# A change to a kernel

A Trainium2 kernel in raw Bass. Each change is traced through the code before it is run; then its result is given, and at the end why.

## The inputs

From the reference program:

~~~python
kernel_name = 'mk_conv_attn_hybrid_d2_conv_nchw256_58ef96'
~~~

The reference program's inputs, by name, type and shape:

~~~text
x: float32 [2, 256, 64, 64]
L0_conv_qw: float32 [64, 16, 3, 3]
L0_conv_kw: float32 [64, 16, 3, 3]
L0_conv_vw: float32 [64, 16, 3, 3]
L0_conv_c1w: float32 [64, 64, 1, 1]
L0_conv_c1b: float32 [64]
L0_conv_gnw: float32 [64]
L0_conv_gnb: float32 [64]
L1_attn_in_proj_w: float32 [2, 1024, 256]
L1_attn_conv_w: float32 [2, 512, 4]
L1_attn_conv_b: float32 [2, 512]
L1_attn_x_proj_w: float32 [2, 48, 512]
L1_attn_dt_proj_w: float32 [2, 512, 16]
L1_attn_dt_proj_b: float32 [2, 512]
L1_attn_A_log: float32 [2, 512, 16]
L1_attn_Dp: float32 [2, 512]
L1_attn_out_proj_w: float32 [2, 256, 512]
L1_attn_ln_g: float32 [256]
L1_attn_ln_b: float32 [256]
L1_attn_w1: float32 [512, 256]
L1_attn_b1: float32 [512]
L1_attn_w2: float32 [256, 512]
L1_attn_b2: float32 [256]
L1_ffn_gate_w: float32 [256, 8]
L1_ffn_gate_b: float32 [8]
L1_ffn_w1: float32 [8, 256, 1024]
L1_ffn_b1: float32 [8, 1024]
L1_ffn_w2: float32 [8, 1024, 256]
L1_ffn_b2: float32 [8, 256]
~~~

## The kernel

This version passes the check below. Parts that the changes do not touch are left out, as marked.

~~~python
import concourse.bass as bass
from concourse import mybir
from contextlib import ExitStack
F32 = mybir.dt.float32
BF16 = mybir.dt.bfloat16
U32 = mybir.dt.uint32
I32 = mybir.dt.int32
ALU = mybir.AluOpType
ACT = mybir.ActivationFunctionType
AX = mybir.AxisListType
ds = bass.ds
P = 128
B, C, IMG = 2, 256, 64
L = IMG * IMG
# ... lines 15 to 18 left out
CH = 512
# ... lines 20 to 25 left out
ONE = 1
def scratch(nc, name, shape, dt=F32):
    return nc.dram_tensor(name, shape, dt, kind="Internal").ap()
def stand(eng, sem):
    eng.sem_inc(sem, 1)
def phase_semaphores(nc, ctx, prefix):
    taken, counted_from_one = [], []
    def sem(name, first=ONE):
        taken.append(nc.alloc_semaphore(prefix + name))
        if first:
            counted_from_one.append(taken[-1])
        return taken[-1]
# ... lines 38 to 53 left out
def conv_phase(nc, ctx, ident, x, qw, kw, vw, c1w, c1b, gnw, gnb, q_split, k_split, v_split):
    def sb(name, shape, dt=F32):
        return ctx.enter_context(nc.sbuf_tensor(name, shape, dt))
    sem, start_semaphores = phase_semaphores(nc, ctx, "")
# ... lines 58 to 64 left out
    gated = sb("gated", [P, L])
# ... lines 66 to 87 left out
    stood = sem("conv_stood")
# ... lines 89 to 110 left out
    with nc.Block() as block:
# ... lines 112 to 124 left out
            def step(i, b, last_pair):
                if not last_pair:
                    pool.wait_ge(qres_ready, ONE + i + 1)
                    pool.wait_ge(q_stored, ONE + i * 48)
                    pool.tensor_copy(qp[1][:, :], resid[:, :]).then_inc(q2_ready, 1)
                    pool.wait_ge(q2_ready, ONE + i + 1)
                    pool.tensor_tensor(qp[2][:, :], resid[:, :], qp[1][:, :], ALU.subtract).then_inc(q3_ready, 1)
            pairs(pool, step)
        @block.sync
        def _(sp):
            def load(i):
                sp.dma_start(ximg[:, :], x[ds(i * P, P), :]).then_inc(x_loaded, 16)
# ... lines 137 to 280 left out
        def _(dve):
# ... lines 282 to 285 left out
            class Links:
                def __init__(s, turn):
                    s.turn, s.n = turn, 0
# ... lines 289 to 378 left out
def attention_phase(nc, ctx, ident, q_split, k_split, v_split, attn_out):
    def sb(name, shape, dt=F32):
        return ctx.enter_context(nc.sbuf_tensor(name, shape, dt))
    sem, start_semaphores = phase_semaphores(nc, ctx, "")
# ... lines 383 to 401 left out
    scale = 1.0 / 16.0
# ... lines 403 to 417 left out
    with nc.Block() as block:
        @block.sync
        def _(sp):
            def load(h, j):
                rows = ds(h * DH, DH)
                top, bottom = slice(0, DH), slice(DH, P)
                for dst, part, src in ((qa[j][top], 0, q_split), (qa[j][bottom], 1, q_split),
                                       (ka[j][top], 0, k_split), (ka[j][bottom], 0, k_split),
                                       (kb[j][top], 1, k_split), (kb[j][bottom], 1, k_split),
                                       (qb[j][top], 0, q_split), (qb[j][bottom], 2, q_split),
                                       (kc[j][top], 2, k_split), (kc[j][bottom], 0, k_split)):
                    sp.dma_start(dst, src[part, rows, :]).then_inc(loaded[j], 16)
                sp.dma_start(vv[j][:, :, :].rearrange("p t c -> p (t c)"), v_split[h]).then_inc(loaded[j], 16)
            def store(h, j):
                sp.wait_ge(o_ready, ONE + (h + 1) * QT + 1)
                sp.dma_start(attn_out[h], oh[:, j, :, :].rearrange("p t c -> p (t c)")).then_inc(o_stored, 16)
# ... lines 434 to 498 left out
            def step(g, t, u, before, after):
                if not before:
                    exps(g, u, 0)
                for k in range(TG):
                    his(g, k)
                    if k in EXPS_AT:
                        c = EXPS_AT.index(k) + 1
                        if c < EC:
                            exps(g, u, c)
                        elif after:
                            exps(g + 1, 1 - u, 0)
# ... lines 510 to 534 left out
                def step(g, t, u, before, after):
                    for k in range(TG):
                        if after:
                            for c in range(SC):
                                if SCORES_AT[c] == k:
                                    copies(g + 1, 1 - u, c)
                        if after and k == MAX_AT:
                            maximum(g + 1, 1 - u)
                        los(g, u, k)
                        if before and k == FINISH_AT:
                            finish(g - 1, t - 1, 1 - u)
                    if not after:
                        finish(g, t, u)
# ... lines 548 to 558 left out
def tokens_phase(nc, ctx, ident, x, attn_out, t1, u1):
    def sb(name, shape, dt=F32):
        return ctx.enter_context(nc.sbuf_tensor(name, shape, dt))
    sem, start_semaphores = phase_semaphores(nc, ctx, "")
# ... lines 563 to 574 left out
    n_ready, u_turned, u_ready, stood = (sem(f"tk_{n}") for n in ("n_ready", "u_turned", "u_ready", "stood"))
    stored = [sem(f"tk_stored{j}") for j in range(2)]
    N = B * NCH
# ... lines 578 to 583 left out
    with nc.Block() as block:
# ... lines 585 to 620 left out
        def _(act):
            def body(n, j, b, c):
# ... lines 623 to 629 left out
                act.activation(ut[:, j, :, :], ps_u[:, j, :, :], ACT.Copy).then_inc(u_ready, 1)
# ... lines 631 to 665 left out
def mamba_phase(nc, ctx, ident, w, u1, m_dirs):
    def sb(name, shape, dt=F32):
        return ctx.enter_context(nc.sbuf_tensor(name, shape, dt))
    sem, start_semaphores = phase_semaphores(nc, ctx, "mb_")
    N = B * NCH
    K = 4
    HK = K // 2
    S = 16
    R = 16
    BC = 2 * S
    W = CH + 3
    SLOTS = 2 * S
# ... lines 678 to 681 left out
    wout = sb("wout", [P, 2, K, C])
    cw, cb = sb("cw", [P, 2, K, 4]), sb("cb", [P, 2, K])
    cwd = sb("cwd", [P, 2, K, 4, P])
    dtb, dskip = sb("dtb", [P, 2, K]), sb("dskip", [P, 2, K])
# ... lines 686 to 689 left out
    xpre = sb("xpre", [P, K, W])
    halo = sb("halo", [P, 2, K, 3])
    xs = sb("xs", [P, 2, K, CH])
    zs = sb("zs", [P, K, CH])
    dt = sb("dt", [P, 2, K, CH])
    dtx = sb("dtx", [P, 2, K, CH])
    gt = sb("gt", [P, K, CH])
    xf = sb("xf", [P, CH])
    xbc = sb("xbc", [P, 2, CH], BF16)
    pick = sb("pick", [P, BC], BF16)
    bb = sb("bb", [P, S, CH])
    cc = sb("cc", [P, 2, CH])
# ... lines 702 to 707 stand in the diff
    ps_y = ctx.enter_context(nc.psum_tensor("mb_ps_y", [P, HK, CH], F32))
    win_loaded, w_loaded, consts, a_exp, a_neg, diag_ready = (sem(n) for n in ("win_loaded", "w_loaded", "consts", "a_exp", "a_neg", "diag_ready"))
    u_loaded = [sem(f"u_loaded{j}") for j in range(2)]
# ... lines 711 to 757 stand in the diff
        s = Step(0, 0, tail=False)
        s.k, s.nj, s.nn, s.scanning = -1, 0, 0, False
        s.table = {name: i for i, name in enumerate(BEGIN)}
# ... lines 761 to 769 stand in the diff
        begin(before())
        step(Step(0, 0, tail=False))
        step(Step(0, 1))
# ... lines 773 to 780 stand in the diff
    def bank(s, *name):
# ... lines 782 to 791 stand in the diff
        return slice(HK * h, HK * h + HK)
    start_semaphores()
    with nc.Block() as block:
        @block.sync
        def _(sp):
            def load(k, j, n):
                sp.dma_start(u[:, j, :, :].rearrange("p k l -> p (k l)"), u1[n if j == 0 else (N - 1) - n]).then_inc(u_loaded[j], 16)
            load(0, 0, 0)
# ... lines 800 to 802 left out
            for dst, src in ((wx[:, :, :, BC:2 * BC], w["x_proj_w"][:, :, :, R:].rearrange("j k p e -> p j k e")),
                             (wx[:, :, :, 2 * BC:3 * BC], w["x_proj_w"][:, :, :, R:].rearrange("j k p e -> p j k e")),
                             (wx[:, :, :, 3 * BC:P], w["x_proj_w"][:, :, :, R:].rearrange("j k p e -> p j k e")),
                             (wx[:, :, :, 0:R], w["x_proj_w"][:, :, :, 0:R].rearrange("j k p e -> p j k e")),
                             (wdt[:, :, :], w["dt_proj_w"].rearrange("j r d -> r j d")),
                             (wout[:, :, :, :], w["out_proj_w"].rearrange("j k p e -> p j k e")),
                             (cw[:, :, :, :], w["conv_w"].rearrange("j (k p) t -> p j k t", p=P)),
                             (amat[:, :, :, :], w["A_log"].rearrange("j (k p) s -> p j k s", p=P))):
                for j in range(2):
                    sp.dma_start(dst[:, j], src[:, j]).then_inc(w_loaded, 16)
                    n += 1
            sp.dma_start(win[:, 1], w["in_proj_w"][1].rearrange("k p e -> p k e")).then_inc(w_loaded, 16)
            n += 1
            for dst, src in ((cb, "conv_b"), (dtb, "dt_proj_b"), (dskip, "Dp")):
                for j in range(2):
                    for k in range(K):
# ... lines 819 to 878 stand in the diff
                    pe.matmul(ps_c[:, :], pick[:, row:row + 1].broadcast_to([P, P]), xbc[:, j, :], start=True, stop=True).then_inc(c_spread, 1)
            def accumulate(s, q):
                k, r = (s.k, q) if q >= 0 else (s.k - 1, q + SLOTS)
                if r in C_ON_DVE:
                    pe.wait_ge(hc_dve, ONE + k * len(C_ON_DVE) + C_ON_DVE.index(r) + 1)
                else:
                    pe.wait_ge(hc_pool, ONE + k * len(C_ON_POOL) + C_ON_POOL.index(r) + 1 + 2)
                if r % S == 0:
                    pe.wait_ge(y_ready, ONE + k * 2 + r // S)
# ... lines 888 to 936 stand in the diff
                        spread_c(s, q - C_LAG)
                    accumulate(s, q - SUM_LAG)
                out_proj(s, 0)
                out_proj(s, 1)
            pe.wait_ge(consts, ONE + N_CONSTS)
            pe.wait_ge(win_loaded, ONE + 16)
            run(pe, begin, step, end)
        @block.scalar
        def _(act):
            def data(j):
                return slice(3, W) if j == 0 else slice(0, CH)
# ... lines 948 to 967 stand in the diff
                if e == 0 and s.tail:
                    act.wait_ge(gated, ONE + s.k * 2)
                ps = take(s, "z", e)
                act.activation(zs[:, e, :], ps, ACT.Copy).then_inc(p_free, 1)
            def silus(s):
                if s.front:
                    act.wait_ge(p_free, taken(s, "conv", K - 1))
                    act.activation(xs[:, s.nj], xs[:, s.nj], ACT.Silu).then_inc(silu_x, 1)
                if s.scanning:
                    act.wait_ge(p_free, taken(s, "z", K - 1))
                    act.activation(zs[:, :, :], zs[:, :, :], ACT.Silu).then_inc(silu_z, 1)
                act.preload_act_table_set("natural_log_exp_and_others")
# ... lines 980 to 986 stand in the diff
                act.activation(xbc[2 * BC:P, s.nj, :], xf[2 * BC:P, :], ACT.Copy).then_inc(x_part2, 1)
            def dt_parts(s, k):
                if k == 0:
                    act.wait_ge(da_ready, ONE + (s.k * SLOTS * 2 if s.scanning else 0))
                    act.wait_ge(bx_done, ONE + (s.k * SLOTS if s.scanning else 0))
                ps = take(s, "dt", k)
                act.activation(dt[:, s.nj, k, :], ps, ACT.Relu, bias=dtb[:, s.nj, k:k + 1])
                act.activation(dtx[:, s.nj, k, :], ps, ACT.Abs, bias=dtb[:, s.nj, k:k + 1]).then_inc(p_free, 1)
            def soft(s, h):
                act.wait_ge(p_free, taken(s, "dt", HK * h + HK - 1))
# ... lines 997 to 1012 stand in the diff
                    act.wait_ge(dt_ready, ONE + k * 2 + r // S + 1)
                for kk in range(HK):
                    e = 2 * r + kk
                    act.wait_ge(scanned, ONE + k * SLOTS * 2 + exp_after(e) + 1 + 4)
                    blk = HK * (r // S) + kk
                    act.activation(ps_da[:, exp_bank(e), :], dt[:, j, blk, :], ACT.Exp,
                                   scale=amat[:, j, blk, r % S:r % S + 1]).then_inc(da_ready, 1)
            def save(s, q):
                j, k, r, n = (s.j, s.k, q, s.n + 1) if q >= 0 else (s.nj, s.k - 1, q + SLOTS, s.nn)
                act.wait_ge(scanned, ONE + (k * SLOTS + r + 2) * 2 + 4)
                stand(act, stood)
                end = CH - 1 if j == 0 else 0
                i = r % S
                act.activation(state[:, j, i:i + 2, half(r // S)], hh[:, r % RING:r % RING + 2, :, end],
                               ACT.Identity, scale=kept(n)).then_inc(saved, 1)
            def out_copy(s, h):
                if h == 0:
                    act.wait_ge(mo_stored, ONE + s.k * 16 - 16)
                ps = take(s, "out", h)
                act.activation(mo[:, 2 * h:2 * h + 2, :].rearrange("p t c -> p (t c)"), ps, ACT.Copy).then_inc(p_free, 1)
                if h == 1:
                    act.wait_ge(p_free, taken(s, "out", h))
                    act.sem_inc(out_copied, 2)
            def step(s):
                for q in range(SLOTS):
                    if q % 2 == 0 and (q or s.tail):
# ... lines 1039 to 1082 stand in the diff
                    dt_parts(s, e)
# ... lines 1084 to 1091 stand in the diff
                save(s, -2)
                out_copy(s, 0)
                out_copy(s, 1)
            act.wait_ge(consts, ONE + N_CONSTS)
            run(act, begin, step, end)
        @block.gpsimd
        def _(pool):
            pool.memset(keep[:, :], 1.0).then_inc(consts, 1)
# ... lines 1100 to 1103 left out
            pool.memset(halo[:], 0.0).then_inc(consts, 1)
            pool.memset(wx[:], 0.0).then_inc(consts, 1)
            pool.memset(pick[:, :], 0.0).then_inc(consts, 1)
            for q in range(3):
                pool.wait_ge(consts, ONE + 7 + q)
                pool.affine_select(out=pick[:, :], in_=pick[:, :], compare_op=ALU.not_equal, fill=1.0, base=-(q + 1) * BC,
                                   pattern=[[-1, BC]], channel_multiplier=1).then_inc(consts, 1)
            pool.wait_ge(consts, ONE + N_CONSTS - 1)
            pool.sem_inc(consts, 1)
            def input_part(s, q):
# ... lines 1114 to 1129 stand in the diff
                pool.wait_ge(p_free, taken(s, "xp", 0))
                pool.tensor_tensor(xf[2 * BC:P, :], xf[2 * BC:P, :], xbc[2 * BC:P, s.nj, :], ALU.subtract).then_inc(x_res, 1)
                pool.wait_ge(x_res, ONE + s.k + 2)
            def split(s):
                if s.scanning:
                    pool.wait_ge(bx_done, ONE + s.k * SLOTS + SPLIT_AT + B_AHEAD + 1)
                pool.wait_ge(x_part2, ONE + s.k + 2)
                pool.tensor_tensor(xbc[3 * BC:P, s.nj, :], xf[3 * BC:P, :], xbc[3 * BC:P, s.nj, :], ALU.subtract).then_inc(x_split, 1)
                pool.wait_ge(x_split, ONE + s.k + 2)
            def add_dt(s, j, k, h):
                pool.wait_ge(soft_done, ONE + k * 2 + h + 1)
                pool.tensor_tensor(dt[:, j, half(h)], dt[:, j, half(h)], dtx[:, j, half(h)], ALU.add).then_inc(dt_ready, 1)
            def weigh(s, j, k, h):
                pool.wait_ge(dt_ready, ONE + k * 2 + h + 1)
                pool.tensor_tensor(dtx[:, j, half(h)], dt[:, j, half(h)], xs[:, j, half(h)], ALU.mult).then_inc(dtx_ready, 1)
# ... lines 1145 to 1154 stand in the diff
                        input_part(s, q + B_AHEAD)
                    if q - C_LAG in C_ON_POOL:
                        output_part(s, q - C_LAG)
                    if q == DTADD_AT[1]:
                        add_dt(s, s.j, s.k, 1)
                    if q == DTX_AT[1]:
                        weigh(s, s.j, s.k, 1)
                    if q == GATE_AT[1] and s.tail:
                        gate(s, s.nj, s.k - 1, 1)
                    if q == GATE_AT[0]:
                        gate(s, s.j, s.k, 0)
                    if s.front:
                        if q == RES_AT:
                            residual(s)
                        if q == SPLIT_AT:
                            split(s)
                        if q == DTADD_AT[0]:
# ... lines 1172 to 1174 left out
            def begin(s):
                residual(s)
                split(s)
                add_dt(s, s.nj, s.k + 1, 0)
                weigh(s, s.nj, s.k + 1, 0)
                for q in range(B_AHEAD):
                    input_part(s, SLOTS + q)
# ... lines 1182 to 1185 left out
        def _(dve):
            def scans(s, q):
                if q == 0:
                    dve.wait_ge(saved, ONE + s.k * S)
                dve.wait_ge(bx_done, ONE + s.k * SLOTS + q + 1)
                for kk in range(HK):
                    e = 2 * q + kk
                    blk = HK * (q // S) + kk
                    dve.wait_ge(da_ready, ONE + s.k * SLOTS * 2 + e + 1)
                    h, a = hh[:, q % RING, kk, :], ps_da[:, exp_bank(e), :]
                    if s.j:
                        h, a = h[:, ::-1], a[:, ::-1]
                    dve.tensor_tensor_scan(h, a, h, state[:, s.j, q % S, blk:blk + 1], ALU.mult, ALU.add).then_inc(scanned, 1)
            def outputs(s, q):
                k, r = (s.k, q) if q >= 0 else (s.k - 1, q + SLOTS)
                if r in C_ON_DVE:
                    dve.wait_ge(saved, ONE + k * S + r // 2 + 1 + S)
                    dve.wait_ge(c_spread, ONE + k * len(C_ON_DVE) + C_ON_DVE.index(r) + 1)
                    dve.tensor_tensor(hh[:, r % RING], hh[:, r % RING], ps_c[:, :].unsqueeze(1).broadcast_to([P, HK, CH]),
# ... lines 1205 to 1213 stand in the diff
                for q in range(SLOTS):
                    if q == SKIP_AT[1] and s.tail:
                        skip(s, s.nj, s.k - 1, 1)
                    if q == SKIP_AT[0]:
                        skip(s, s.j, s.k, 0)
                    scans(s, q)
                    if q >= C_LAG or s.tail:
                        outputs(s, q - C_LAG)
            def begin(s):
                dve.wait_ge(w_loaded, ONE + 16 * N_MAMBA_W)
                for j in range(2):
                    for k in range(K):
                        for t in range(4):
                            last = dve.tensor_scalar(cwd[:, j, k, t, :], ident[:, :], cw[:, j, k, t:t + 1], None, ALU.mult)
                last.then_inc(diag_ready, 1)
                dve.wait_ge(a_exp, ONE + 1)
                dve.tensor_scalar(amat[:], amat[:], -1.0, None, ALU.mult).then_inc(a_neg, 1)
# ... lines 1231 to 1238 left out
def mlp_phase(nc, ctx, ident, w, t1, m_dirs, t2, xn, lg, xbuf):
    def sb(name, shape, dt=F32):
        return ctx.enter_context(nc.sbuf_tensor("ml_" + name, shape, dt))
    sem, start_semaphores = phase_semaphores(nc, ctx, "ml_")
    N = B * NCH
# ... lines 1244 to 1257 left out
    ps_y = ctx.enter_context(nc.psum_tensor("ml_ps_y", [P, 2, CH], F32))
# ... lines 1259 to 1265 left out
        sem(n) for n in ("m_ready", "skip_step", "skip_ready", "bn_step", "var_ready", "std_ready", "rstd_ready"))
    h_normed, x_normed, turned, turned_copied = (sem(n) for n in ("h_normed", "x_normed", "turned", "turned_copied"))
    f_ready, hid_ready, act_ready, y_ready, t2_ready = (sem(n) for n in ("f_ready", "hid_ready", "act_ready", "y_ready", "t2_ready"))
    l_ready, lg_ready, stood, m_copied = sem("l_ready"), sem("lg_ready"), sem("stood"), sem("m_copied")
    def run(eng, step):
        step(-1, 1, None)
        step(0, 0, None)
        step(1, 1, None)
        with eng.Fori(0, (N - 4) // 2) as h:
            step(h * 2 + 2, 0, h)
            step(h * 2 + 3, 1, h)
        step(N - 2, 0, None)
        step(N - 1, 1, None)
        step(N, 0, None)
# ... lines 1280 to 1285 left out
    def use(i, what):
        if isinstance(i, int) and i <= 0:
            return i + 1
        if isinstance(i, int) and i >= N - 1:
            return i + N - 1
        return i * 2 + (what == "c")
    start_semaphores()
    with nc.Block() as block:
# ... lines 1294 to 1348 left out
            def step(i, j, h):
                q = 1 - j
                if has(i, "a"):
                    pool.wait_ge(m_loaded[q], ONE + loads(i, j, h) * 32)
                    pool.tensor_tensor(min_[:, q], min_[:, q], bin_[:, q], ALU.add).then_inc(m_ready, 1)
                    pool.wait_ge(m_ready, ONE + i + 2)
                    pool.wait_ge(t_loaded[q], ONE + loads(i, j, h) * 16)
                    pool.tensor_tensor(tin[:, q], tin[:, q], min_[:, q], ALU.add).then_inc(skip_step, 1)
                    pool.wait_ge(skip_step, ONE + i + 2)
                    pool.tensor_tensor(tin[:, q], tin[:, q], b2[:, :].unsqueeze(1).broadcast_to([P, 4, C]), ALU.add).then_inc(skip_ready, 1)
# ... lines 1359 to 1435 left out
        def _(dve):
            def biased_logits(i):
                dve.wait_ge(l_ready, ONE + i)
                dst = lg[:, 4 * i - 4:4 * i, :] if isinstance(i, int) else lg[:, ds(i * 4 - 4, 4), :]
# ... lines 1440 to 1494 left out
def routing_phase(nc, ctx, lg, tri, slot, scat, weight):
    def sb(name, shape, dt=F32):
        return ctx.enter_context(nc.sbuf_tensor("rt_" + name, shape, dt))
    sem, start_semaphores = phase_semaphores(nc, ctx, "rt_")
    T, E = B * QT, EXPERTS
# ... lines 1500 to 1503 left out
    pos, kept, fslot, fscat = sb("pos", [P, T]), sb("kept", [P, T]), sb("fslot", [P, T]), sb("fscat", [P, T])
# ... lines 1505 to 1507 left out
        sem(n) for n in ("consts", "dve_step", "sh_ready", "ex_ready", "hot_ready", "counted", "done"))
# ... lines 1509 to 1566 left out
def experts_phase(nc, ctx, ident, w, xn, scat, xbuf, ybuf):
    def sb(name, shape, dt=F32):
        return ctx.enter_context(nc.sbuf_tensor("ex_" + name, shape, dt))
    sem, start_semaphores = phase_semaphores(nc, ctx, "ex_")
# ... lines 1571 to 1580 left out
    ps_y = ctx.enter_context(nc.psum_tensor("ex_ps_y", [P, 2, CH], F32))
    b1c, b2c = sb("b1c", [P, 2, FB]), sb("b2c", [P, 2, C])
    b_loaded, bias_ready = sem("b_loaded"), sem("bias_ready")
    w_loaded = [sem(f"w_loaded{j}") for j in range(2)]
    x_loaded = [sem(f"x_loaded{j}") for j in range(2)]
    turned, x_copied, h_ready, relued, y_ready, y_added, stood = (
        sem(n) for n in ("turned", "x_copied", "h_ready", "relued", "y_ready", "y_added", "stood"))
# ... lines 1588 to 1591 left out
    N = B * NCH
# ... lines 1593 to 1720 left out
def gather_phase(nc, ctx, ident, ybuf, slot, weight, t2, out):
    def sb(name, shape, dt=F32):
        return ctx.enter_context(nc.sbuf_tensor("ga_" + name, shape, dt))
    sem, _ = phase_semaphores(nc, ctx, "ga_")
    N = B * NCH
# ... lines 1726 to 1737 left out
        sem(n) for n in ("zeroed", "weighed", "masked", "chosen", "kept_step", "added", "turned", "copied"))
# ... lines 1739 to 1826 left out
def hybrid_kernel(nc, a, out):
# ... lines 1828 to 1832 left out
    with ExitStack() as whole:
# ... lines 1834 to 1859 left out
        lg, weight = (whole.enter_context(nc.sbuf_tensor(*v, F32)) for v in (("lg", [P, B * QT, EXPERTS]), ("weight", [P, B * QT])))
# ... lines 1861 to 1899 left out
~~~

## The check

Each version is built for the chip and then run in the instruction-level simulator with its race detector on. The run must end, and the outputs must be finite and agree with the reference within bounds. A version can fail by a data race, a semaphore race, a deadlock, NaN or inf, wrong values, a read of memory that it has not written, or a refusal by the build. The simulator fills memory that was never written with NaN and refuses most reads of bytes that still belong to an earlier tile. The race detector takes semaphore waits and drains, with what follows from them, as order. Queue order serves between TensorE's matmuls and transposes, except in the row-tile case below; on another engine it does not order a compute instruction's write after an earlier compute instruction's read, whatever the distance. It also counts as data races, when nothing orders them, two engines on one PSUM bank and 32-partition quadrant, reads included; two matmuls from different row tiles of one tiling mode into one bank and quadrant; and two Pool instructions in which different Q7 cores both read or both write the same 16 partitions, the cores being counted from each operand's start partition. A wait on an engine's compute instruction covers its earlier compute instructions. Most reads of SBUF or PSUM bytes last written under another tensor's name are refused, padding included.

## Change 1, to the kernel above

~~~diff
--- before.py
+++ after.py
@@ -702,6 +702,7 @@
     hh = sb("hh", [P, RING, HK, CH])
     state = sb("state", [P, 2, S, K])
     mo = sb("mo", [P, 4, C])
+    bcd = scratch(nc, "mb_bc", (2, BC, CH))
     ps_p = ctx.enter_context(nc.psum_tensor("mb_ps_p", [P, 2, CH], F32))
     ps_c = ctx.enter_context(nc.psum_tensor("mb_ps_c", [P, CH], F32))
     ps_da = ctx.enter_context(nc.psum_tensor("mb_ps_da", [P, 3, CH], F32))
@@ -711,47 +712,46 @@
     p_ready, p_free = sem("p_ready"), sem("p_free")
     halo_done, silu_x, silu_z = sem("halo_done"), sem("silu_x"), sem("silu_z")
     x_res, x_part2, x_split = sem("x_res"), sem("x_part2"), sem("x_split")
+    xp_taken, bc_stored, b_loaded, c_loaded = sem("xp_taken"), sem("bc_stored"), sem("b_loaded"), sem("c_loaded")
     soft_exp, soft_done, dt_ready, dtx_ready = (sem(n) for n in ("soft_exp", "soft_done", "dt_ready", "dtx_ready"))
     c_spread, da_ready, bx_done, scanned, saved, hc_dve, hc_pool, summed = (sem(n) for n in ("c_spread", "da_ready", "bx_done", "scanned", "saved", "hc_dve", "hc_pool", "summed"))
     y_ready, gated, mo_stored, stood, out_copied = (sem(n) for n in ("y_ready", "gated", "mo_stored", "stood", "out_copied"))
     B_AHEAD, C_LAG, SUM_LAG = 3, 2, 4
-    C_ON_POOL = (1, 5, 7, 9, 11, 13, 17, 20, 26)
+    C_ON_POOL = (5, 7, 9, 11, 13, 15, 17, 28)
     C_ON_DVE = tuple(q for q in range(SLOTS) if q not in C_ON_POOL)
-    B_SLOT = {**{q - 4: q for q in range(4, S)}, **{SLOTS - 4 + i: S + i for i in range(4)}}
-    X_AT, CONV_AT, Z_AT = (0, 1, 2, 3), (6, 9, 11, 14), (8, 10, 13, 15)
-    HALO_AT, SILU_AT, XP_AT, PART2_AT, DT_AT, SOFT_AT = 4, 17, 18, 21, (20, 20, 21, 21), (22, 23)
-    OUT_AT = (22, 26)
+    PE_CONV, PE_Z, PE_OUT, PE_XP = ((0, 1), (3, 4), (7, 8), (11, 12)), (6, 10, 13, 14), ((16, 17), (22, 23)), (18, 19)
+    PE_DT, PE_X = (20, 20, 21, 21), (25, 27, 28, 30)
+    ACT_CONV, ACT_Z, ACT_OUT, ACT_XP = (5, 5, 9, 13), (7, 11, 14, 15), (18, 24), 20
+    ACT_DT, ACT_X = (21, 21, 22, 22), (26, 28, 29, 31)
+    SILU_AT, PART2_AT, SOFT_AT = 16, 22, (22, 23)
     SKIP_AT = (20, 4)
-    RES_AT, SPLIT_AT, DTADD_AT, DTX_AT, GATE_AT = 20, 23, (24, 0), (26, 2), (30, 5)
+    RES_AT, SPLIT_AT, DTADD_AT, DTX_AT, GATE_AT = 21, 23, (24, 0), (26, 2), (27, 5)
     N_CONSTS = 11
-    def order(tail, front):
+    def order(tail, front, later):
         names = []
         for q in range(SLOTS):
-            if q in B_SLOT and (front or B_SLOT[q] < S):
-                names.append(("b", B_SLOT[q]))
-            if q - 1 in C_ON_POOL:
-                names.append(("c", q - 1))
-            names += [("x", e) for e in range(K) if front and X_AT[e] == q]
-            names += [("conv", e) for e in range(K) if front and CONV_AT[e] == q]
-            names += [("z", e) for e in range(K) if Z_AT[e] == q]
-            names += [("out", h) for h in range(2) if tail and OUT_AT[h] == q]
-            names += [("xp", 0)] if front and XP_AT == q else []
-            names += [("dt", e) for e in range(K) if front and DT_AT[e] == q]
+            names += [("conv", e) for e in range(K) if front and PE_CONV[e][0] == q]
+            names += [("z", e) for e in range(K) if PE_Z[e] == q]
+            names += [("out", h) for h in range(2) if tail and PE_OUT[h][0] == q]
+            names += [("xp", 0)] if front and PE_XP[0] == q else []
+            names += [("dt", e) for e in range(K) if front and PE_DT[e] == q]
+            names += [("x", e) for e in range(K) if later and PE_X[e] == q]
         return {name: i for i, name in enumerate(names)}
-    BEGIN = [("x", e) for e in range(K)] + [("conv", e) for e in range(K)] + [("xp", 0)] + [("dt", e) for e in range(K)] + [("b", S + i) for i in range(4)]
-    USES, FIRST_USES = len(order(True, True)), len(order(False, True))
+    BEGIN = ([("first", e) for e in range(K)] + [("conv", e) for e in range(K)] + [("x", e) for e in range(K)] +
+             [("xp", 0)] + [("dt", e) for e in range(K)])
+    USES, FIRST_USES = len(order(True, True, True)), len(order(False, True, True))
     def exp_bank(e):
         return 1 if e == 2 * SLOTS - 1 else e % 3
     def exp_after(e):
         earlier = [p for p in range(e) if exp_bank(p) == exp_bank(e)]
         return earlier[-1] if earlier else [p for p in range(2 * SLOTS) if exp_bank(p) == exp_bank(e)][-1] - 2 * SLOTS
     class Step:
-        def __init__(s, n, j, tail=True, front=True):
-            s.n, s.j, s.tail, s.front = n, j, tail, front
+        def __init__(s, n, j, tail=True, front=True, later=True):
+            s.n, s.j, s.tail, s.front, s.later = n, j, tail, front, later
             s.k = n * 2 + j
             s.nj, s.nn = 1 - j, n + j
             s.scanning = True
-            s.table = order(tail, front)
+            s.table = order(tail, front, later)
             s.use0 = len(BEGIN) + FIRST_USES - USES + s.k * USES if tail else len(BEGIN)
             s.parity = (len(BEGIN) + FIRST_USES - USES + j * USES if tail else len(BEGIN)) % 2
     def before():
@@ -761,9 +761,9 @@
         s.use0 = s.parity = 0
         return s
     def after():
-        s = Step(N, 0, front=False)
+        s = Step(N, 0, front=False, later=False)
         s.table = {("out", 0): 0, ("out", 1): 1}
-        s.use0 = len(BEGIN) + FIRST_USES - USES + 2 * N * USES - (USES - len(order(True, False)))
+        s.use0 = len(BEGIN) + FIRST_USES + (2 * N - 3) * USES + len(order(True, True, False)) + len(order(True, False, False))
         s.parity = s.use0 % 2
         return s
     def run(eng, begin, step, end):
@@ -773,8 +773,11 @@
         with eng.Fori(1, N - 1) as n:
             for j in range(2):
                 step(Step(n, j))
-        step(Step(N - 1, 0))
-        step(Step(N - 1, 1, front=False))
+        step(Step(N - 1, 0, later=False))
+        last = Step(N - 1, 1, front=False, later=False)
+        last.use0 -= USES - len(order(True, True, False))
+        last.parity = last.use0 % 2
+        step(last)
         end(after())
     def use(s, *name):
         return s.use0 + s.table[name]
@@ -782,10 +785,6 @@
         return ps_p[:, (s.parity + s.table[name]) % 2, :]
     def taken(s, *name):
         return ONE + use(s, *name) + 1 + 2
-    def b_taken(s, q):
-        return taken(s, "b", q - SLOTS + S if q >= SLOTS else q) if q >= 4 else ONE + s.use0 - 4 + q + 1 + 2
-    def cc_place(s, q):
-        return (s.j * len(C_ON_POOL) + C_ON_POOL.index(q)) % 2
     def kept(n):
         return keep[:, n:n + 1] if isinstance(n, int) else keep[:, ds(n, 1)]
     def half(h):
@@ -819,60 +818,89 @@
                         sp.dma_start(dst[:, j, k:k + 1], w[src][j, k * P:(k + 1) * P].unsqueeze(1)).then_inc(w_loaded, 16)
                         n += 1
             assert n == N_MAMBA_W
+            NPC = len(C_ON_POOL)
+            def load_c(k, j, r):
+                sp.wait_ge(hc_pool, ONE + k * NPC + r - 1 + 2)
+                stand(sp, stood)
+                sp.dma_start(cc[:, r % 2, :], bcd[j, S + C_ON_POOL[r] % S].partition_broadcast(P)).then_inc(c_loaded, 16)
+            def store_bc(k, j):
+                sp.wait_ge(xp_taken, ONE + k + 1)
+                stand(sp, stood)
+                sp.dma_start(bcd[j], xf[BC:2 * BC, :]).then_inc(bc_stored, 16)
+                sp.wait_ge(bc_stored, ONE + (k + 1) * 16)
+                stand(sp, stood)
+            def load_b(k, j, part, again=True):
+                if again:
+                    sp.wait_ge(bx_done, ONE + (k - 1) * SLOTS + S + 4 * part + 4)
+                    stand(sp, stood)
+                sp.dma_start(bb[:, 4 * part:4 * part + 4, :].rearrange("p s l -> p (s l)"),
+                             bcd[j, 4 * part:4 * part + 4, :].rearrange("s l -> (s l)").partition_broadcast(P)).then_inc(b_loaded, 16)
             def store(k, j, n):
                 sp.wait_ge(out_copied, ONE + (k + 1) * 2)
                 stand(sp, stood)
                 sp.dma_start(m_dirs[j, n], mo[:, :, :].rearrange("p t c -> p (t c)")).then_inc(mo_stored, 16)
+            def step(s):
+                for r in range(NPC - 1):
+                    load_c(s.k, s.j, r)
+                if s.later:
+                    sp.wait_ge(silu_z, ONE + s.k + 1)
+                    stand(sp, stood)
+                    load(s.k + 2, s.j, s.n + 1)
+                load_c(s.k, s.j, NPC - 1)
+                if s.front:
+                    store_bc(s.k + 1, s.nj)
+                    load_b(s.k + 1, s.nj, 0)
+                    load_b(s.k + 1, s.nj, 1)
+                if s.tail:
+                    store(s.k - 1, s.nj, s.nn - 1)
+                if s.front:
+                    load_b(s.k + 1, s.nj, 2)
+                    load_b(s.k + 1, s.nj, 3)
+            def begin(s):
+                store_bc(0, 0)
+                for part in range(4):
+                    load_b(0, 0, part, False)
             load(1, 1, 0)
-            with sp.Fori(0, N - 1) as n:
-                for j in range(2):
-                    sp.wait_ge(silu_z, ONE + n * 2 + j + 1)
-                    stand(sp, stood)
-                    load(n * 2 + j + 2, j, n + 1)
-                    store(n * 2 + j, j, n)
-            store(2 * N - 2, 0, N - 1)
-            store(2 * N - 1, 1, N - 1)
+            run(sp, begin, step, lambda s: store(2 * N - 1, 1, N - 1))
             sp.wait_ge(mo_stored, ONE + 32 * N)
         @block.tensor
         def _(pe):
-            def fill(s, name, mms):
-                pe.wait_ge(p_free, ONE + use(s, *name) + 1)
-                for out, lhsT, rhs, start, stop in mms(bank(s, *name)):
+            def fill(s, name, mms, part=0, parts=1):
+                if part == 0:
+                    pe.wait_ge(p_free, ONE + use(s, *name) + 1)
+                todo = mms(bank(s, *name))
+                each = len(todo) // parts
+                for out, lhsT, rhs, start, stop in todo[part * each:(part + 1) * each]:
                     last = pe.matmul(out, lhsT, rhs, start=start, stop=stop)
-                last.then_inc(p_ready, 1)
+                if part == parts - 1:
+                    last.then_inc(p_ready, 1)
             def in_proj(s, name, e, j):
                 fill(s, name, lambda ps: [(ps, win[:, j, k, e * P:(e + 1) * P], u[:, j, k, :], k == 0, k == 1)
                                           for k in range(2)])
             def x_in(s, e):
                 if e == 0:
-                    pe.wait_ge(u_loaded[s.nj], ONE + (s.nn + 1) * 16)
-                in_proj(s, ("x", e), e, s.nj)
-            def conv(s, e):
-                if e == 0:
+                    pe.wait_ge(u_loaded[s.j], ONE + (s.n + 2) * 16)
+                in_proj(s, ("x", e), e, s.j)
+            def conv(s, e, part=0, parts=1):
+                if e == 0 and part == 0:
                     if not s.scanning:
                         pe.wait_ge(diag_ready, ONE + 1)
                     pe.wait_ge(halo_done, ONE + s.k + 2)
                 taps = [(t, t if s.nj == 0 else 3 - t) for t in range(4)]
-                fill(s, ("conv", e), lambda ps: [(ps, cwd[:, s.nj, e, t, :], xpre[:, e, at:at + CH], t == 0, t == 3) for t, at in taps])
-            def x_proj(s):
+                fill(s, ("conv", e), lambda ps: [(ps, cwd[:, s.nj, e, t, :], xpre[:, e, at:at + CH], t == 0, t == 3) for t, at in taps],
+                     part, parts)
+            def x_proj(s, part=0, parts=1):
                 pe.wait_ge(silu_x, ONE + s.k + 2)
                 fill(s, ("xp", 0), lambda ps: [(ps, wx[:, s.nj, k, :], xs[:, s.nj, k, :], k == 0, k == K - 1)
-                                               for k in range(K)])
+                                               for k in range(K)], part, parts)
             def dt_proj(s, k):
                 if k == 0:
                     pe.wait_ge(p_free, taken(s, "xp", 0))
                 fill(s, ("dt", k), lambda ps: [(ps, wdt[:, s.nj, k * P:(k + 1) * P], xf[0:R, :], True, True)])
-            def spread_b(s, i):
-                if i == S:
-                    pe.wait_ge(x_split, ONE + s.k + 2)
-                row = i % S
-                fill(s, ("b", i), lambda ps: [(ps, pick[:, row:row + 1].broadcast_to([P, P]),
-                                               xbc[:, s.j if i < S else s.nj, :], True, True)])
-            def spread_c_pool(s, q):
-                row = S + q % S
-                fill(s, ("c", q), lambda ps: [(ps, pick[:, row:row + 1].broadcast_to([P, P]), xbc[:, s.j, :], True, True)])
             def spread_c(s, q):
                 j, k, r = (s.j, s.k, q) if q >= 0 else (s.nj, s.k - 1, q + SLOTS)
+                if r == 0:
+                    pe.wait_ge(x_split, ONE + k + 1)
                 if r in C_ON_DVE:
                     pe.wait_ge(hc_dve, ONE + k * len(C_ON_DVE) + C_ON_DVE.index(r))
                     row = S + r % S
@@ -888,49 +916,52 @@
                 for kk in range(HK):
                     last = pe.matmul(ps_y[:, kk, :], ident[:, :], hh[:, r % RING, kk, :], start=(r % S == 0), stop=(r % S == S - 1))
                 last.then_inc(summed, 1)
-            def out_proj(s, h):
-                if h == 0:
+            def out_proj(s, h, part=0, parts=1):
+                if h == 0 and part == 0:
                     pe.wait_ge(gated, ONE + s.k * 2)
                 fill(s, ("out", h), lambda ps: [(ps[:, t * C:(t + 1) * C], gt[:, k, (2 * h + t) * P:(2 * h + t + 1) * P],
-                                                 wout[:, s.nj, k, :], k == 0, k == K - 1) for t in range(2) for k in range(K)])
+                                                 wout[:, s.nj, k, :], k == 0, k == K - 1) for t in range(2) for k in range(K)], part, parts)
             def step(s):
                 for q in range(SLOTS):
+                    first = (q - SUM_LAG) % S == 0
+                    if not first and (q >= SUM_LAG or s.tail):
+                        accumulate(s, q - SUM_LAG)
                     if q >= C_LAG or s.tail:
                         spread_c(s, q - C_LAG)
-                    if q in B_SLOT and (s.front or B_SLOT[q] < S):
-                        spread_b(s, B_SLOT[q])
-                    if q - 1 in C_ON_POOL:
-                        spread_c_pool(s, q - 1)
+                    if s.front:
+                        for e in range(K):
+                            if q in PE_CONV[e]:
+                                conv(s, e, PE_CONV[e].index(q), 2)
                     for e in range(K):
-                        if s.front and X_AT[e] == q:
-                            x_in(s, e)
-                    for e in range(K):
-                        if s.front and CONV_AT[e] == q:
-                            conv(s, e)
-                    for e in range(K):
-                        if Z_AT[e] == q:
+                        if PE_Z[e] == q:
                             in_proj(s, ("z", e), K + e, s.j)
                     for h in range(2):
-                        if s.tail and OUT_AT[h] == q:
-                            out_proj(s, h)
-                    if s.front and XP_AT == q:
-                        x_proj(s)
+                        if s.tail and q in PE_OUT[h]:
+                            out_proj(s, h, PE_OUT[h].index(q), 2)
+                    if s.front:
+                        if q in PE_XP:
+                            x_proj(s, PE_XP.index(q), 2)
+                        for e in range(K):
+                            if PE_DT[e] == q:
+                                dt_proj(s, e)
                     for e in range(K):
-                        if s.front and DT_AT[e] == q:
-                            dt_proj(s, e)
-                    if q >= SUM_LAG or s.tail:
+                        if s.later and PE_X[e] == q:
+                            x_in(s, e)
+                    if first:
                         accumulate(s, q - SUM_LAG)
             def begin(s):
+                pe.wait_ge(u_loaded[0], ONE + 16)
                 for e in range(K):
-                    x_in(s, e)
+                    in_proj(s, ("first", e), e, 0)
                 pe.wait_ge(w_loaded, ONE + 16 * N_MAMBA_W)
                 for e in range(K):
                     conv(s, e)
+                pe.wait_ge(u_loaded[1], ONE + 16)
+                for e in range(K):
+                    in_proj(s, ("x", e), e, 1)
                 x_proj(s)
                 for e in range(K):
                     dt_proj(s, e)
-                for i in range(4):
-                    spread_b(s, S + i)
             def end(s):
                 for q in range(SUM_LAG):
                     if q < C_LAG:
@@ -948,20 +979,19 @@
             def take(s, *name):
                 act.wait_ge(p_ready, ONE + use(s, *name) + 1)
                 return bank(s, *name)
-            def x_copy(s, e):
-                ps = take(s, "x", e)
-                act.activation(xpre[:, e, data(s.nj)], ps, ACT.Copy).then_inc(p_free, 1)
-            def halos(s):
-                act.wait_ge(p_free, taken(s, "x", K - 1))
+            def x_copy(s, name, j):
+                ps = take(s, *name)
+                act.activation(xpre[:, name[1], data(j)], ps, ACT.Copy).then_inc(p_free, 1)
+            def halos(s, name, j, k, n):
+                act.wait_ge(p_free, taken(s, *name))
                 stand(act, stood)
-                j = s.nj
                 edge, spot = (slice(CH, W), slice(0, 3)) if j == 0 else (slice(0, 3), slice(CH, W))
-                act.activation(xpre[:, :, spot], halo[:, j], ACT.Identity, scale=kept(s.nn)).then_inc(halo_done, 1)
-                act.wait_ge(halo_done, ONE + s.k + 2)
+                act.activation(xpre[:, :, spot], halo[:, j], ACT.Identity, scale=kept(n)).then_inc(halo_done, 1)
+                act.wait_ge(halo_done, ONE + k + 1)
                 act.activation(halo[:, j], xpre[:, :, edge], ACT.Copy)
             def conv_copy(s, e):
                 if e == 0 and s.tail:
-                    act.wait_ge(gated, ONE + s.k * 2)
+                    act.wait_ge(y_ready, ONE + s.k * 2)
                 ps = take(s, "conv", e)
                 act.activation(xs[:, s.nj, e, :], ps, ACT.Identity, bias=cb[:, s.nj, e:e + 1]).then_inc(p_free, 1)
             def z_copy(s, e):
@@ -980,7 +1010,10 @@
             def xp_copy(s):
                 ps = take(s, "xp", 0)
                 act.wait_ge(x_split, ONE + s.k + 1)
-                act.activation(xf[:, :], ps, ACT.Copy)
+                if s.scanning:
+                    act.wait_ge(bc_stored, ONE + (s.k + 1) * 16)
+                    stand(act, stood)
+                act.activation(xf[:, :], ps, ACT.Copy).then_inc(xp_taken, 1)
                 act.activation(xbc[:, s.nj, :], ps, ACT.Copy).then_inc(p_free, 1)
             def xp_part2(s):
                 act.wait_ge(x_res, ONE + s.k + 2)
@@ -997,16 +1030,6 @@
                 act.activation(dtx[:, s.nj, half(h)], dtx[:, s.nj, half(h)], ACT.Exp, scale=-1.0).then_inc(soft_exp, 1)
                 act.wait_ge(soft_exp, ONE + (s.k + 1) * 2 + h + 1)
                 act.activation(dtx[:, s.nj, half(h)], dtx[:, s.nj, half(h)], ACT.Ln, bias=one[:, 0:1]).then_inc(soft_done, 1)
-            def b_copy(s, i):
-                if s.scanning and (i >= S or s.tail):
-                    act.wait_ge(bx_done, ONE + (s.k if i >= S else s.k - 1) * SLOTS + S + i % S + 1)
-                ps = take(s, "b", i)
-                act.activation(bb[:, i % S, :], ps, ACT.Copy).then_inc(p_free, 1)
-            def c_copy(s, q):
-                r = s.k * len(C_ON_POOL) + C_ON_POOL.index(q)
-                act.wait_ge(hc_pool, ONE + r - 1 + 2)
-                ps = take(s, "c", q)
-                act.activation(cc[:, cc_place(s, q), :], ps, ACT.Copy).then_inc(p_free, 1)
             def decays(s, q):
                 j, k, r = (s.j, s.k, q) if q < SLOTS else (s.nj, s.k + 1, q - SLOTS)
                 if r % S == 0:
@@ -1039,44 +1062,44 @@
                         save(s, q - 2)
                     if q + 1 < SLOTS or s.front:
                         decays(s, q + 1)
-                    if q in B_SLOT and (s.front or B_SLOT[q] < S):
-                        b_copy(s, B_SLOT[q])
-                    if q - 1 in C_ON_POOL:
-                        c_copy(s, q - 1)
                     for e in range(K):
-                        if s.front and X_AT[e] == q:
-                            x_copy(s, e)
-                    if s.front and HALO_AT == q:
-                        halos(s)
-                    for e in range(K):
-                        if s.front and CONV_AT[e] == q:
+                        if s.front and ACT_CONV[e] == q:
                             conv_copy(s, e)
                     for e in range(K):
-                        if Z_AT[e] == q:
+                        if ACT_Z[e] == q:
                             z_copy(s, e)
-                    for h in range(2):
-                        if s.tail and OUT_AT[h] == q:
-                            out_copy(s, h)
                     if SILU_AT == q:
                         silus(s)
-                    if s.front and XP_AT == q:
-                        xp_copy(s)
-                    if s.front and PART2_AT == q:
-                        xp_part2(s)
+                    for h in range(2):
+                        if s.tail and ACT_OUT[h] == q:
+                            out_copy(s, h)
+                    if s.front:
+                        if ACT_XP == q:
+                            xp_copy(s)
+                        for e in range(K):
+                            if ACT_DT[e] == q:
+                                dt_parts(s, e)
+                        if PART2_AT == q:
+                            xp_part2(s)
+                        for h in range(2):
+                            if SOFT_AT[h] == q:
+                                soft(s, h)
                     for e in range(K):
-                        if s.front and DT_AT[e] == q:
-                            dt_parts(s, e)
-                    for h in range(2):
-                        if s.front and SOFT_AT[h] == q:
-                            soft(s, h)
+                        if s.later and ACT_X[e] == q:
+                            x_copy(s, ("x", e), s.j)
+                            if e == K - 1:
+                                halos(s, ("x", e), s.j, s.k + 2, s.n + 1)
             def begin(s):
                 for e in range(K):
-                    x_copy(s, e)
-                halos(s)
+                    x_copy(s, ("first", e), 0)
+                halos(s, ("first", K - 1), 0, 0, 0)
                 act.wait_ge(w_loaded, ONE + 16 * N_MAMBA_W)
                 act.activation(amat[:], amat[:], ACT.Exp).then_inc(a_exp, 1)
                 for e in range(K):
                     conv_copy(s, e)
+                for e in range(K):
+                    x_copy(s, ("x", e), 1)
+                halos(s, ("x", K - 1), 1, 1, 0)
                 silus(s)
                 xp_copy(s)
                 for e in range(K):
@@ -1084,8 +1107,6 @@
                 soft(s, 0)
                 soft(s, 1)
                 xp_part2(s)
-                for i in range(4):
-                    b_copy(s, S + i)
                 act.wait_ge(a_neg, ONE + 1)
                 decays(s, SLOTS)
             def end(s):
@@ -1114,16 +1135,16 @@
                 j, k, r = (s.j, s.k, q) if q < SLOTS else (s.nj, s.k + 1, q - SLOTS)
                 if r % S == 0:
                     pool.wait_ge(dtx_ready, ONE + k * 2 + r // S + 1)
-                if r < S:
-                    pool.wait_ge(p_free, b_taken(s, q))
+                if r < S and r % 4 == 0:
+                    pool.wait_ge(b_loaded, ONE + k * 64 + (r // 4 + 1) * 16)
                 pool.wait_ge(summed, ONE + k * SLOTS + r + 1)
                 pool.tensor_tensor(hh[:, r % RING], dtx[:, j, half(r // S)],
                                    bb[:, r % S, :].unsqueeze(1).broadcast_to([P, HK, CH]), ALU.mult).then_inc(bx_done, 1)
             def output_part(s, q):
                 pool.wait_ge(saved, ONE + s.k * S + q // 2 + 1 + S)
-                pool.wait_ge(p_free, taken(s, "c", q))
+                pool.wait_ge(c_loaded, ONE + (s.k * len(C_ON_POOL) + C_ON_POOL.index(q) + 1) * 16)
                 pool.tensor_tensor(hh[:, q % RING], hh[:, q % RING],
-                                   cc[:, cc_place(s, q), :].unsqueeze(1).broadcast_to([P, HK, CH]), ALU.mult).then_inc(hc_pool, 1)
+                                   cc[:, C_ON_POOL.index(q) % 2, :].unsqueeze(1).broadcast_to([P, HK, CH]), ALU.mult).then_inc(hc_pool, 1)
             def residual(s):
                 if s.scanning:
                     pool.wait_ge(bx_done, ONE + s.k * SLOTS + RES_AT + B_AHEAD + 1)
@@ -1145,10 +1166,8 @@
             def gate(s, j, k, h):
                 pool.wait_ge(y_ready, ONE + k * 2 + h + 1)
                 pool.wait_ge(silu_z, ONE + k + 1)
-                if h == 0:
-                    pool.wait_ge(out_copied, ONE + k * 2)
-                dst = gt[:, half(h)] if j == 0 else gt[:, half(h), ::-1]
-                pool.tensor_tensor(dst, xs[:, j, half(h)], zs[:, half(h)], ALU.mult).then_inc(gated, 1)
+                src = zs[:, half(h)] if j == 0 else zs[:, half(h), ::-1]
+                pool.tensor_tensor(gt[:, half(h)], gt[:, half(h)], src, ALU.mult).then_inc(gated, 1)
             def step(s):
                 for q in range(SLOTS):
                     if q + B_AHEAD < SLOTS or s.front:
@@ -1205,9 +1224,12 @@
                                       ALU.mult).then_inc(hc_dve, 1)
             def skip(s, j, k, h):
                 dve.wait_ge(summed, ONE + k * SLOTS + (h + 1) * S + RING)
+                if h == 0:
+                    dve.wait_ge(out_copied, ONE + k * 2)
                 for kk in range(HK):
                     blk = HK * h + kk
-                    last = dve.scalar_tensor_tensor(xs[:, j, blk, :], xs[:, j, blk, :], dskip[:, j, blk:blk + 1], ps_y[:, kk, :],
+                    dst = gt[:, blk, :] if j == 0 else gt[:, blk, ::-1]
+                    last = dve.scalar_tensor_tensor(dst, xs[:, j, blk, :], dskip[:, j, blk:blk + 1], ps_y[:, kk, :],
                                                     ALU.mult, ALU.add)
                 last.then_inc(y_ready, 1)
             def step(s):
~~~

### Trace

1. The hunks in order.
 - New DRAM scratch `bcd` of shape (2, 32, 512).
 - New semaphores `xp_taken`, `bc_stored`, `b_loaded`, `c_loaded`. `C_ON_POOL` now has 8 entries. The slot tables are redrawn per engine; `order`, `BEGIN`, `USES` and `use0` are rebuilt, and a `later` flag is added.
 - `after()` and `run` take new offsets. `b_taken` and `cc_place` go.
 - SP queue: `load_c`, `store_bc`, `load_b`, a new `step` and `begin`.
 - PE: `fill` works in parts, `x_in` runs two steps ahead, `spread_b` and `spread_c_pool` go, and `accumulate` moves.
 - ACT: `halos` and `x_copy` take arguments, `conv_copy` waits on `y_ready`, `xp_copy` waits on `bc_stored`, `b_copy` and `c_copy` go, and the step is reordered.
 - Pool: `b_loaded` and `c_loaded` replace `p_free`. `gate` works in place in `gt` and loses its `out_copied` wait.
 - DVE: `skip` writes `gt` and gains `dve.wait_ge(out_copied, ONE + k * 2)` for h == 0.

2. Counting of `ps_p` uses. `BEGIN` has 4+4+4+1+4 = 17 entries, `USES` is 4+4+2+1+4+4 = 19 and `FIRST_USES` is 17.
 - Step k=1 starts at 17+17-19+19 = 34, which is 17+17.
 - Step k=2N-1 subtracts 19-15 = 4 for the `x` entries missing from step 2N-2.
 - `after()` sums 17+17+(2N-3)*19+15+6, matching the steps before it.
 - Parity inside the loop holds because n advances `use0` by 38, which is even.

3. Do PE fills and ACT takes follow one order? The PE order is conv0, conv1, z0, conv2, z1, conv3, z2, z3, out0, xp, dt0 to dt3, out1, x0 to x3. The ACT slots 5, 5, 7, 9, 11, 13, 14, 15, 18, 20, 21, 21, 22, 22, 24, 26, 28, 29, 31 give the same order. No entry is crossed.

4. `xf` and `bcd`. `store_bc` reads `xf[32:64]` after `xp_taken`. Pool rewrites only `xf[2 * BC:P]`, rows 64 and up. The next `xp_copy` waits `bc_stored, ONE + (s.k + 1) * 16`; at k=0 that is 16, supplied by `store_bc(0, 0)`. Rows 0 to 15 are B and rows 16 to 31 are C, which agrees with the `x_proj_w[..., R:]` columns. The first reads of `bcd` follow the `bc_stored` wait on SP.

5. `cc` slots. `load_c` for r waits for `k*8 + r - 1` completed Pool products. The earlier user of slot r%2 is r-2, which is included; 8 is even, so the step boundary agrees too.

6. `b_loaded` counts. `begin` puts four 16-count DMAs on one semaphore with nothing between them, and Pool waits for `ONE + 16` before using part 0. Can another part's increments meet that wait? The Trainium skill's DMA page states that completion is not FIFO per issuing engine and that two DMAs in flight sharing one semaphore can satisfy an early wait. `c_loaded` has the same form: `load_c` r=0 and r=1 both issue at once in step 0, and Pool waits for 16. This remains a real exposure; whether the detector reports it depends on how it treats one queue's DMAs.

7. `xs` and `gt`. `conv_copy` overwrites `xs[nj]` at ACT slot 5 after `y_ready, ONE + s.k * 2`, so both `skip` halves of k-1 have read it. `gate` no longer reads `xs`. `gt` is now written by DVE's `skip`, so the protection against the previous `out_proj` had to move there. That makes the new `out_copied` wait the one to time.

8. Who increments `out_copied`, and when? The only printed increment is ACT's `act.sem_inc(out_copied, 2)` in `out_copy` with h == 1. Step k takes the out projection of k-1, so after it the value is `ONE + 2k`. SP's `store(k-1)` waits `ONE + k * 2` for exactly that, so no extra base is present. `ACT_OUT = (18, 24)` puts the increment of step k at ACT slot 24.

9. When does DVE wait? `SKIP_AT = (20, 4)`, and the DVE step runs `if q == SKIP_AT[0]: skip(s, s.j, s.k, 0)` before `scans(s, q)`. At k=0 the wait is `ONE + 0` and passes. At k=1 it is `ONE + 2`, which ACT supplies only at slot 24 of step 1. DVE is then halted at slot 20 with scans 0 to 39 of that step done and scan 40 not issued.

10. Can ACT reach slot 24 without scan 40? At slot q ACT runs `decays(s, q + 1)` before `xp_copy` and `out_copy`. At q=20 this is r=21, with e = 42 and 43.
 - `exp_bank(43)` is 1 and `exp_after(43)` is 40, so the wait is `scanned >= ONE + 64 + 40 + 1 + 4`.
 - The 4 is the starting surplus: for e=1 at k=0, `exp_after` is 63-64 = -1, so the wait is `ONE + 4` before any scan.
 - With scans 0 to 39 of step 1 done, `scanned` is `ONE + 64 + 40 + 4`, one short.
 ACT therefore stops in slot 20, before `xp_copy` and well before `out_copy(s, 1)`.

11. Is there another way out? ACT's queue is in order, so `out_copy(s, 1)` cannot overtake the blocked `decays`. DVE cannot issue scan 40 past its own wait. PE's second half of `out1` at slot 23 feeds ACT but does not increment `out_copied`. The old form placed this wait in Pool's `gate` at slot 30, after `OUT_AT[1]` = 26, and Pool ran it outside the scan chain. The cycle is DVE skip(k=1, h=0) → ACT out_copy slot 24 → ACT decays slot 20 → DVE scan 40 → DVE skip.

12. The remaining waits in brief.
 - `halos` in step k raises `halo_done` to `ONE + k + 3`, while the conv of step k waits `ONE + k + 2`.
 - `u_loaded[j]` reaches (n+2)*16 after step n's load, as `x_in` requires; the reload follows `silu_z`, after the z projections.
 - `load_b` waits for the second-half users of each four-row part.
 These close.

13. Weighing. The cycle in steps 9 to 11 is met in step k=1 on every schedule and needs no unusual timing. The shared-count waits of step 6 come earlier in the program but are faults only if the detector treats one queue's completions as unordered. The forecast is a stop: DVE at `out_copied` and ACT at `scanned`, each waiting on the other for ever.

Verdict before the run: it deadlocks (chance of passing: 4 in 100).

### Result

The version failed with a semaphore race.

~~~text
SemaphoreRace: Pool (I-9936) waits for semaphore $183 mb_b_loaded >= 17, which can be met by SP (I-5760) (incremented it to 17) and also by SP (I-5763) (incremented it to 65): on hardware the wait may pass after either.
~~~

## Trying a fix

Step 6 found it: Pool's I-9936 wait for mb_b_loaded >= 17 is meant for SP's I-5760 alone, but I-5763 (to 65) can meet it. Each of the four parts needs its own semaphore; c_loaded needs one per cc slot. Steps 9 to 11's deadlock is mended too.

~~~diff
--- before.py
+++ after.py
@@ -713,5 +713,7 @@
     halo_done, silu_x, silu_z = sem("halo_done"), sem("silu_x"), sem("silu_z")
     x_res, x_part2, x_split = sem("x_res"), sem("x_part2"), sem("x_split")
-    xp_taken, bc_stored, b_loaded, c_loaded = sem("xp_taken"), sem("bc_stored"), sem("b_loaded"), sem("c_loaded")
+    xp_taken, bc_stored = sem("xp_taken"), sem("bc_stored")
+    b_loaded = [sem(f"b_loaded{i}") for i in range(4)]
+    c_loaded = [sem(f"c_loaded{i}") for i in range(2)]
     soft_exp, soft_done, dt_ready, dtx_ready = (sem(n) for n in ("soft_exp", "soft_done", "dt_ready", "dtx_ready"))
     c_spread, da_ready, bx_done, scanned, saved, hc_dve, hc_pool, summed = (sem(n) for n in ("c_spread", "da_ready", "bx_done", "scanned", "saved", "hc_dve", "hc_pool", "summed"))
@@ -720,7 +722,7 @@
     C_ON_POOL = (5, 7, 9, 11, 13, 15, 17, 28)
     C_ON_DVE = tuple(q for q in range(SLOTS) if q not in C_ON_POOL)
-    PE_CONV, PE_Z, PE_OUT, PE_XP = ((0, 1), (3, 4), (7, 8), (11, 12)), (6, 10, 13, 14), ((16, 17), (22, 23)), (18, 19)
+    PE_CONV, PE_Z, PE_OUT, PE_XP = ((0, 1), (3, 4), (7, 8), (11, 12)), (6, 10, 13, 14), ((15, 16), (17, 18)), (18, 19)
     PE_DT, PE_X = (20, 20, 21, 21), (25, 27, 28, 30)
-    ACT_CONV, ACT_Z, ACT_OUT, ACT_XP = (5, 5, 9, 13), (7, 11, 14, 15), (18, 24), 20
+    ACT_CONV, ACT_Z, ACT_OUT, ACT_XP = (5, 5, 9, 13), (7, 11, 14, 15), (17, 19), 20
     ACT_DT, ACT_X = (21, 21, 22, 22), (26, 28, 29, 31)
     SILU_AT, PART2_AT, SOFT_AT = 16, 22, (22, 23)
@@ -823,5 +825,5 @@
                 sp.wait_ge(hc_pool, ONE + k * NPC + r - 1 + 2)
                 stand(sp, stood)
-                sp.dma_start(cc[:, r % 2, :], bcd[j, S + C_ON_POOL[r] % S].partition_broadcast(P)).then_inc(c_loaded, 16)
+                sp.dma_start(cc[:, r % 2, :], bcd[j, S + C_ON_POOL[r] % S].partition_broadcast(P)).then_inc(c_loaded[r % 2], 16)
             def store_bc(k, j):
                 sp.wait_ge(xp_taken, ONE + k + 1)
@@ -835,5 +837,5 @@
                     stand(sp, stood)
                 sp.dma_start(bb[:, 4 * part:4 * part + 4, :].rearrange("p s l -> p (s l)"),
-                             bcd[j, 4 * part:4 * part + 4, :].rearrange("s l -> (s l)").partition_broadcast(P)).then_inc(b_loaded, 16)
+                             bcd[j, 4 * part:4 * part + 4, :].rearrange("s l -> (s l)").partition_broadcast(P)).then_inc(b_loaded[part], 16)
             def store(k, j, n):
                 sp.wait_ge(out_copied, ONE + (k + 1) * 2)
@@ -1137,5 +1139,5 @@
                     pool.wait_ge(dtx_ready, ONE + k * 2 + r // S + 1)
                 if r < S and r % 4 == 0:
-                    pool.wait_ge(b_loaded, ONE + k * 64 + (r // 4 + 1) * 16)
+                    pool.wait_ge(b_loaded[r // 4], ONE + (k + 1) * 16)
                 pool.wait_ge(summed, ONE + k * SLOTS + r + 1)
                 pool.tensor_tensor(hh[:, r % RING], dtx[:, j, half(r // S)],
@@ -1143,5 +1145,5 @@
             def output_part(s, q):
                 pool.wait_ge(saved, ONE + s.k * S + q // 2 + 1 + S)
-                pool.wait_ge(c_loaded, ONE + (s.k * len(C_ON_POOL) + C_ON_POOL.index(q) + 1) * 16)
+                pool.wait_ge(c_loaded[C_ON_POOL.index(q) % 2], ONE + (s.k * (len(C_ON_POOL) // 2) + C_ON_POOL.index(q) // 2 + 1) * 16)
                 pool.tensor_tensor(hh[:, q % RING], hh[:, q % RING],
                                    cc[:, C_ON_POOL.index(q) % 2, :].unsqueeze(1).broadcast_to([P, HK, CH]), ALU.mult).then_inc(hc_pool, 1)
~~~

Each next load on a split semaphore follows Pool's use of the previous one, so no later increment can meet the wait. Both output projections now end on PE by slot 18 and on ACT by slot 19, before DVE's skip at slot 20, and both engines keep the order out0, out1, xp, dt. Four more semaphores are taken. Left-out lines and a further hidden race are the remaining risk. Chance of passing: 70 in 100.

The patched version passed the check.

The pass confirms the split counts and the earlier `out` slots together; no run tested either alone, and the patched version was not run on a chip. It cures the fault: each DMA stays, `out0` moves one slot earlier, and `out1` no longer comes behind `xp` and `dt`. "needs its own semaphore" is too strong: waiting between loads would also do. "keep the order" describes a new one; before, `out1` followed `dt`.

## Why change 1 failed

The deciding rule is that a later increment is safe for a wait that counts a DMA's increment only when it is ordered after that wait or after the increments counted, and these loads are ordered after neither. The Trainium skill's DMA page agrees: completion is not FIFO per issuing engine. A chip is exposed too, since `bb` rows 0 to 3 may be stale when Pool reads them. Before, ACT's `b_copy` and `c_copy` filled the buffers under `p_free`.

The trace in hindsight. Step 6 found the race, with one slip (for `c_loaded` Pool waits for 17, not 16). Step 4 has the same slip: its `bc_stored` wait at k=0 is 17. Step 12 leaves out `ONE` as well: `u_loaded[j]` reaches `ONE + (n + 2) * 16`. Step 13 lost it: "faults only if the detector treats one queue's completions as unordered" kept open what the rule cited in step 6 settles. Pool also meets the wait in its `begin`, before any numbered step, whereas the cycle needs k=1.

The cycle of steps 8 to 11 recounts correctly from the printed lines, but no run shows it, because the race stopped this version first. Step 11 missed a second link: at PE slot 20, `accumulate` of r=16 waits for `y_ready` from the same `skip`, so PE cannot reach the second half of `out1` either. Its "outside the scan chain" is too broad: DVE's `scans` waits for Pool's `bx_done`, and the old wait could be met because ACT's slot 26 needs no scan that Pool's halt at slot 30 holds back. The patched version has neither link: PE ends `out1` at slot 18, `ACT_OUT` is `(17, 19)`, and at slot 19 `decays` needs scans only up to 38.

To carry over. When several increments that may land in any order share one semaphore, check every wait for less than their full total. Where the increments are DMAs', such a wait is a semaphore race unless each increment that it does not count is ordered after the wait, or after the increments that it counts. A race that is met first ends the run before a deadlock that needs a later step.
